# A change to a kernel

A Trainium2 kernel in raw Bass. Each change is traced through the code before it is run; then its result is given, and at the end why.

## The inputs

From the reference program:

~~~python
kernel_name = 'mk_decoder_postln_d1_seqx_r8_6158b8'
~~~

The reference program's inputs, by name, type and shape:

~~~text
x: float32 [32, 64, 128]
ctx_1024: float32 [32, 64, 128]
L0_attn_in_proj_w: float32 [384, 128]
L0_attn_in_proj_b: float32 [384]
L0_attn_out_proj_w: float32 [128, 128]
L0_attn_out_proj_b: float32 [128]
L0_xattn_Wq: float32 [128, 128]
L0_xattn_bq: float32 [128]
L0_xattn_Wk: float32 [128, 128]
L0_xattn_bk: float32 [128]
L0_xattn_Wv: float32 [128, 128]
L0_xattn_bv: float32 [128]
L0_xattn_Wo: float32 [128, 128]
L0_xattn_bo: float32 [128]
L0_ffn_sW1: float32 [1, 128, 512]
L0_ffn_sb1: float32 [1, 512]
L0_ffn_sW2: float32 [1, 512, 128]
L0_ffn_sb2: float32 [1, 128]
L0_ffn_rW1: float32 [15, 128, 256]
L0_ffn_rb1: float32 [15, 256]
L0_ffn_rW2: float32 [15, 256, 128]
L0_ffn_rb2: float32 [15, 128]
L0_ffn_gW: float32 [128, 15]
L0_ffn_gb: float32 [15]
~~~

## The kernel

This version passes the check below. Parts that the changes do not touch are left out, as marked.

~~~python
from contextlib import ExitStack
import concourse.bass as bass
from concourse import mybir
F32 = mybir.dt.float32
I32 = mybir.dt.int32
BF16 = mybir.dt.bfloat16
ALU = mybir.AluOpType
ACT = mybir.ActivationFunctionType
AX_X = mybir.AxisListType.X
P = 128
E = 128
S, B = 32, 64
T = S * B
NG = T // P
# ... lines 15 to 17 left out
OCT = 4
PAIRS = 4
EPS = 1e-5
W_Q, W_K, W_V, W_O, X_Q, X_K, X_V, X_O = (i * E for i in range(8))
C_ID = 0
C_HG = 128
C_H4 = 132
C_N2 = 136
C_PAR = 138
C_TRI = 140
C_POS = C_TRI + P
C_END = C_POS + 1
# ... lines 30 to 34 left out
TOPK = 3
EW = FE + 2 * E + 2
ROOM = T + P
NT = (TOPK * T + NE * (P - 1)) // P
# ... lines 39 to 42 left out
SOON = (NC - 1) * 4 * TOPK
NB = 8
NS = 5
XW = E + 2
ROWS = NE * ROOM + P
K_IOTA, K_BASE, K_T, K_TP, K_J = 0, NE, 2 * NE, 2 * NE + TABLE, 2 * NE + 2 * TABLE
K_L = K_J + T // P
K_FIRST = K_L + NE * NE
K_RUN = K_FIRST + NE
K_END = K_RUN + RUNS + 1
def build(nc, x_t, x_n, ctx_k, ctx_v, w_pack, c_pack, b_col, b_row, e_w, e_b2, g_w, g_b, k_row, dst_rows, out):
    v_scr = nc.dram_tensor("v_scr", [T, E], F32).ap()
    x1_scr = nc.dram_tensor("x1_scr", [T, E], F32).ap()
    x_srt = nc.dram_tensor("x_srt", [ROWS, XW], F32).ap()
    y_tok = nc.dram_tensor("y_tok", [NT * P + TOPK * T, E], F32).ap()
    with ExitStack() as ctx:
        def sb(name, shape, dt=F32):
            return ctx.enter_context(nc.sbuf_tensor(name, shape, dt))
        def sem(name):
            return ctx.enter_context(nc.semaphore(name))
        psum = ctx.enter_context(nc.psum_tensor("psum", [P, 8 * 512], F32))
        bank = [psum[:, 512 * i:512 * i + 512] for i in range(8)]
        weights = sb("weights", [P, 8 * E])
        consts = sb("consts", [P, C_END])
        bias_cols = sb("bias_cols", [P, 3])
# ... lines 68 to 74 stand in the diff
        ctxT_k = sb("ctxT_k", [P, OCT, 4, P])
        ctxT_v = sb("ctxT_v", [P, OCT, 4, P])
        v_rows = sb("v_rows", [P, NG, E])
        v_blocks = sb("v_blocks", [P, B, E])
        q_heads = sb("q_heads", [P, 2, 16, 128])
        k_heads = sb("k_heads", [P, 2, 4, 512])
        maxes = sb("maxes", [P, 2, 16], BF16)
        probs = sb("probs", [P, 3, 512])
        prob_sums = sb("prob_sums", [P, 2, 16])
        inv_sums = sb("inv_sums", [P, 2, 16])
        turned_room = sb("turned_room", [P, 2048])
        x1_pre = sb("x1_pre", [P, 2, 4, E])
        bn1 = sb("bn1", [P, 2, 4, 6])
        mean_var1 = sb("mean_var1", [P, 2, 4, 2])
        rstd1 = sb("rstd1", [P, 2, 4])
        k_heads2 = sb("k_heads2", [P, 2, OCT, 512])
        v_pairs = sb("v_pairs", [P, NP, 8, 2, 16])
        maxes2 = sb("maxes2", [P, 2, B], BF16)
        prob_sums2 = sb("prob_sums2", [P, 2, B])
        inv_sums2 = sb("inv_sums2", [P, 2, B])
        bn2 = sb("bn2", [P, 2, 4, 6])
        mean_var2 = sb("mean_var2", [P, 2, 4, 2])
        rstd2 = sb("rstd2", [P, 2, 4])
        nmean2 = sb("nmean2", [P, 2, 4])
# ... lines 99 to 104 left out
        ones = sb("ones", [P, P], BF16)
        pad = sb("pad", [P, XW])
        route_in = sb("route_in", [P, 4, NE + 8])
        route_exp = sb("route_exp", [P, 4, NE + TOPK])
        chosen = sb("chosen", [P, NG, NE], BF16)
        chosen_sum = sb("chosen_sum", [P, NE])
        carry = sb("carry", [P, NC + 1, NE], BF16)
        y_rows = sb("y_rows", [P, TABLE], I32)
        slot = sb("slot", [P, NG * TOPK], mybir.dt.uint32)
        ends = sb("ends", [P, NE], I32)
        totals = sb("totals", [P, NL, NE])
        more_sum = sb("more_sum", [P, NL + 1, NE])
        run_end = sb("run_end", [P, NL, NE])
        run_over = sb("run_over", [P, RUNS + 2])
        run_data = sb("run_data", [P, 2, RUNS + 1])
        tile_data = sb("tile_data", [P, 32])
        t_data = sb("t_data", [P, 32], I32)
        used_f = sb("used_f", [1, TABLE])
        done_count = sb("done_count", [1, 2])
        t_late = sb("t_late", [1, NB], I32)
        t_landed = sb("t_landed", [1, 2, NB], I32)
        logit_sum = sb("logit_sum", [P, NG])
        top_experts = sb("top_experts", [P, 4, 8], mybir.dt.uint32)
        x1 = x_rows
# ... lines 129 to 134 stand in the diff
        bn3 = probs[:, 2, 0:NG * 6].rearrange("p (g a) -> p g a", g=NG)
        mean_var3 = probs[:, 2, NG * 6:NG * 8].rearrange("p (g a) -> p g a", g=NG)
        rstd3 = probs[:, 2, NG * 8:NG * 9]
        nmean3 = probs[:, 2, NG * 9:NG * 10]
        var_eps3 = probs[:, 2, NG * 10:NG * 11]
        newton3 = probs[:, 2, NG * 11:NG * 12]
        selected = probs[:, 0, 0:4 * TOPK * NE].rearrange("p (a b) -> p a b", b=NE)
        one_hot = probs[:, 0, 256:256 + 4 * TOPK * NE].rearrange("p (g k e) -> p g k e", g=4, k=TOPK)
        gates = probs[:, 1, 0:NG * (NE + 1)].rearrange("p (g e) -> p g e", g=NG)
        ctx_room = expert_w[:, 0:6, 0:512]
        ctx_row, kT, v_turned = ctx_room[:, 0:2, :], ctx_room[:, 2:4, :], ctx_room[:, 4:6, :]
        x1T_room = xT
        x1T_out = x1T_room.rearrange("p (o l c t n) -> p c n l t o", o=OCT, l=4, c=NC, t=16, n=2)
        q_heads2 = q_heads_room.rearrange("p (a b h) -> p a b h", a=2, h=4)
        probs2 = k_heads_room[:, 0:3072].rearrange("p (a b) -> p a b", a=3)
        o_rowsT = k_heads_room[:, 3072:4096].rearrange("p (a b) -> p a b", a=2)
        out_cols = turned_room[:, :].rearrange("p (a b) -> p a b", a=2)
        out_rows = v_rows[:, :, :].rearrange("p g e -> p (g e)").rearrange("p (a b) -> p a b", a=2)
        o = NG * TOPK * XW
        q_row = v_blocks_room[:, o:o + 512]
        qT = v_blocks_room[:, o + 512:o + 1536].rearrange("p (a b) -> p a b", a=2)
        payloads = v_blocks_room[:, 0:NG * TOPK * XW].rearrange("p (g k e) -> p g k e", g=NG, k=TOPK)
        x2 = payloads[:, :, 0, 0:E]
        acc = x_rows
        ctx_kv_room = k_heads2[:, :, :, :].rearrange("p a o m -> p (a o m)")
        v_pairs_room = v_pairs[:, :, :, :, :].rearrange("p g a b c -> p (g a b c)")
        b2_blocks = v_pairs_room[:, 0:8 * E].rearrange("p (h a) -> p h a", h=2)
        routed_y = [q_heads_room[:, 0:2048].rearrange("p (g e) -> p g e", e=E),
                    q_heads_room[:, 2048:4096].rearrange("p (g e) -> p g e", e=E),
                    ctxT_v[:, :, :, :].rearrange("p o a b -> p (o a b)").rearrange("p (g e) -> p g e", e=E)]
        x2T = ctxT_k[:, :, :, :].rearrange("p o a b -> p (o a b)")
        gatesT = ctx_kv_room[:, 3072:3072 + 2 * P].rearrange("p (a b) -> p a b", a=2)
        h_shared = [xT[:, :].rearrange("p (a b c) -> p a b c", a=2, b=2),
                    turned_room[:, :].rearrange("p (a b c) -> p a b c", a=2, b=2)]
        table_room = k_heads_room[:, 0:RUNS * NE]
        stage = ctx_kv_room[:, 0:NS * EW].rearrange("p (a b) -> p a b", a=NS)
        x_tile = k_heads_room[:, 0:NB * XW].rearrange("p (a b) -> p a b", a=NB)
        o = NB * XW
        x_tileT = k_heads_room[:, o:o + 2 * P].rearrange("p (a b) -> p a b", a=2)
        o += 2 * P
        h_tile = k_heads_room[:, o:o + 4 * P].rearrange("p (a f b) -> p a f b", a=2, f=2)
        o += 4 * P
# ... lines 177 to 183 stand in the diff
        s_const = sem("s_const")
        s_xT = [sem(f"s_xT{c}") for c in range(NC)]
        s_x_rows = sem("s_x_rows")
        s_prep = sem("s_prep")
        s_x_biased = sem("s_x_biased")
        s_bias_rows = sem("s_bias_rows")
        s_v_zero = sem("s_v_zero")
        s_v_proj = sem("s_v_proj")
        s_v_rows = sem("s_v_rows")
        s_v_stored = [sem(f"s_v_stored{c}") for c in range(NC)]
        s_v_blocks = [sem(f"s_v_blocks{c}") for c in range(NC)]
        s_q_proj = sem("s_q_proj")
        s_k_proj = sem("s_k_proj")
        s_q_heads = sem("s_q_heads")
        s_k_heads = sem("s_k_heads")
        s_scores = sem("s_scores")
        s_maxes = sem("s_maxes")
        s_shifted = sem("s_shifted")
        s_exps = sem("s_exps")
        s_inv_sums = sem("s_inv_sums")
        s_probs = sem("s_probs")
        s_probs_turned = sem("s_probs_turned")
        s_head_psum = sem("s_head_psum")
        s_head_out = sem("s_head_out")
        s_attn_proj = sem("s_attn_proj")
# ... lines 209 to 265 left out
        s_k_heads2 = sem("s_k_heads2")
# ... lines 267 to 306 left out
        def reload_y(queue, c):
            for k in range(TOPK):
                queue.dma_start(routed_y[k][:, 4 * c:4 * c + 4, :],
                                y_tok[NT * P:NT * P + TOPK * T, :].rearrange("(k p g) e -> k p g e", g=NG, p=P)[k][:, 4 * c:4 * c + 4, :]
# ... lines 311 to 322 left out
        def _(sp):
# ... lines 324 to 334 left out
            def v_by_batch(c):
                sp.wait_ge(s_v_stored[c], 16)
                for g in range(4):
                    src = v_scr.rearrange("(b t) e -> t b e", t=S)[:, 16 * c:16 * c + 16, 32 * g:32 * g + 32]
# ... lines 339 to 360 left out
            sp.wait_ge(s_k_heads2, OCT)
# ... lines 362 to 409 left out
            landed = landed_by(1, TOPK * T // P)
# ... lines 411 to 423 left out
        def _(pe):
            pe.wait_ge(s_const, 48)
            def proj_v(c):
# ... lines 427 to 429 left out
                for j in range(4):
                    g = 4 * c + j
                    mm = pe.matmul(bank[6 + c % 2][:, E * j:E * j + E], xT[:, P * g:P * g + P], weights[:, W_V:W_V + E],
                                   start=True, stop=True)
                mm.then_inc(s_v_proj, 1)
            bank0_reader = [None]
            def bank0_free():
                if bank0_reader[0]:
                    pe.wait_ge(*bank0_reader[0])
            def proj_q(c):
                pe.wait_ge(s_xT[c], 16)
                bank0_free()
                bank0_reader[0] = (s_q_heads, c + 1)
                pe.matmul(bank[0][:, :], weights[:, W_Q:W_Q + E], xT[:, 512 * c:512 * c + 512],
                          start=True, stop=True).then_inc(s_q_proj, 1)
            def proj_k(c):
                pe.wait_ge(s_xT[c], 16)
                if c >= 1:
                    pe.wait_ge(s_k_heads, c)
                pe.matmul(bank[1][:, :], weights[:, W_K:W_K + E], xT[:, 512 * c:512 * c + 512],
                          start=True, stop=True).then_inc(s_k_proj, 1)
            def scores(g):
                c, j = g // 4, g % 4
                if g == 0:
                    pe.wait_ge(s_prep, 2)
                pe.wait_ge(s_q_heads, c + 1)
                pe.wait_ge(s_k_heads, c + 1)
                if g >= 2:
# ... lines 458 to 465 stand in the diff
                pe.matmul(bank[2 + g % 2][:, :], neg_id[:, :], maxes[:, g % 2, :].unsqueeze(2).broadcast_to([P, 16, 32]),
                          start=False, stop=True, skip_group_check=True).then_inc(s_shifted, 1)
            def weighted(g):
                pe.wait_ge(s_probs_turned, g + 1)
                pe.wait_ge(s_v_blocks[g // 4], 64)
                if g >= 2:
                    pe.wait_ge(s_head_out, g - 1)
                for b in range(4):
                    for h in range(4):
                        o = 128 * b + 32 * h
                        mm = pe.matmul(bank[4 + g % 2][32 * h:32 * h + 32, 32 * b:32 * b + 32],
                                       v_blocks[:, 4 * g + b, h:E:4], probs_turned[:, g % 2, o:o + 32],
                                       start=True, stop=True)
                mm.then_inc(s_head_psum, 1)
            def out_proj(g):
                c, j = g // 4, g % 4
                pe.wait_ge(s_head_out, g + 1)
                if g == 0:
                    pe.wait_ge(s_v_rows, NC)
                if j == 0 and c >= 2:
                    pe.wait_ge(s_x1T, c - 1)
                pe.matmul(bank[6 + c % 2][:, E * j:E * j + E], head_out[:, g % 2, :], weights[:, W_O:W_O + E],
                          start=True, stop=True).then_inc(s_attn_proj, 1)
            def proj_ctx(i):
# ... lines 490 to 504 left out
                for j in range(4):
                    mm = pe.matmul(bk[:, E * j:E * j + E], src[:, o, j, :], weights[:, w:w + E], start=True, stop=True)
                mm.then_inc(s_ctx_proj, 1)
            def x1_turned(c):
# ... lines 509 to 511 left out
                for j in range(4):
                    pe.wait_ge(s_x1, 4 * c + j + 1)
                    bk = bank[LAST_BANK[j] if c == NC - 1 else 6 + c % 2]
                    mm = pe.transpose(bk[:, P * j:P * j + P], x1_pre[:, c % 2, j, :], ident)
                    if j == 3 or c == NC - 1:
                        mm.then_inc(s_x1_turned, 1)
            def proj_cq(o):
                if o == 0:
                    pe.wait_ge(s_q_heads, NC)
                    pe.wait_ge(s_k_heads, NC)
                    pe.wait_ge(s_ctx_row, CTX_EARLY - 1)
                    pe.wait_ge(s_exps, NG)
                    pe.wait_ge(s_head_out, NG)
                    pe.wait_ge(s_x1T, NC)
                if o >= 1:
                    pe.wait_ge(s_q_row, o)
                for j in range(4):
                    mm = pe.matmul(bank[4][:, E * j:E * j + E], x1T_room[:, 512 * o + P * j:512 * o + P * j + P],
                                   weights[:, X_Q:X_Q + E], start=True, stop=True)
                mm.then_inc(s_cq_proj, 1)
            def scores2(p):
                o, m = p // PAIRS, 2 * (p % PAIRS)
                if o == 0:
                    pe.wait_ge(s_q_first, 1 if p == 0 else 2)
                    pe.wait_ge(s_q_first_v, 1 if p == 0 else 2)
                else:
                    pe.wait_ge(s_q_heads2, o)
                pe.wait_ge(s_k_heads2, o + 1)
                if p >= 2:
                    pe.wait_ge(s_exps2, p - 1)
                for r in range(2):
                    for a in range(2):
                        for n in range(2):
                            cols = slice(64 * (m + n), 64 * (m + n) + 64)
                            mm = pe.matmul(bank[2 * (p % 2) + a][64 * n:64 * n + 64, 256 * r:256 * r + 256],
                                           k_heads2[64 * a:64 * a + 64, r, o, cols], q_heads2[64 * a:64 * a + 64, o % 2, cols, :],
                                           start=(r == 0), stop=False, skip_group_check=True)
                mm.then_inc(s_scores2, 1)
            def subtract_max2(p):
                pe.wait_ge(s_maxes2, p + 1)
                for k in range(2):
                    mm = pe.matmul(bank[2 * (p % 2) + k], neg_id[:, :], maxes2[:, p % 2, :].unsqueeze(1).unsqueeze(3).broadcast_to([P, 2, B, 4]),
                                   start=False, stop=True, skip_group_check=True)
                mm.then_inc(s_shifted2, 1)
            def weighted2(p):
                pe.wait_ge(s_probs2, p + 1)
                pe.wait_ge(s_v_pairs, p // PAIRS + 1)
                if p >= 2:
                    pe.wait_ge(s_out_cols, p - 1)
                pr = probs2[:, p % 3, :].rearrange("p (t h j) -> p h j t", h=2, j=8)
                for b in range(2):
                    for q in range(4):
                        j = 2 * q + b
                        mm = pe.matmul(bank[6 + p % 2][32 * q:32 * q + 32, 128 * b:128 * b + 128],
                                       v_pairs[:, p, j, :, :].rearrange("p a b -> p (a b)"), pr[:, :, j, :],
                                       start=True, stop=True)
                mm.then_inc(s_out_psum, 1)
            chain_reader = {4: (s_q_row, OCT), 5: (s_ctx_row, 2 * OCT)}
            def chain_bank(c, reader):
                b = CHAIN_BANK[c]
                if b in chain_reader:
                    pe.wait_ge(*chain_reader[b])
                chain_reader[b] = reader
                return bank[b]
            def orow_turned(c):
                pe.wait_ge(s_out_rows, c + 1)
                bk = chain_bank(c, (s_o_rowsT, c + 1))
                for h in range(2):
                    for n in range(2):
                        j = 2 * n + h
                        r = 512 * h + 256 * n + P * h
                        mm = pe.transpose(bk[:, P * j:P * j + P], out_rows[:, c % 2, r:r + P], ident)
                mm.then_inc(s_o_turned, 1)
            def out_proj2(c):
                bk = chain_bank(c, (s_ln2, 4 * c + 1))
                for j in range(4):
                    mm = pe.matmul(bk[:, E * j:E * j + E], o_rowsT[:, c % 2, P * j:P * j + P], weights[:, X_O:X_O + E],
                                   start=True, stop=True)
                mm.then_inc(s_cross_proj, 1)
            def x2_turned(c):
                pe.wait_ge(s_x2, 4 * c + 4)
                bk = chain_bank(c, (s_x2T, c + 1))
                for j in range(4):
                    mm = pe.transpose(bk[:, P * j:P * j + P], x2[:, 4 * c + j, :], ident)
                mm.then_inc(s_x2_turned, 1)
            def logits(c):
                bk = chain_bank(c, (s_logits_shifted, 2 * c + 1))
                for j in range(4):
                    g = 4 * c + j
                    mm = pe.matmul(bk[:, 16 * j:16 * j + NE], x2T[:, P * g:P * g + P], router_w[:, :], start=True, stop=True)
                mm.then_inc(s_logits, 1)
            def ranks(c):
                pe.wait_ge(s_chosen, c + 1)
                bk = chain_bank(c, (s_selected, c + 1))
                for j in range(4):
# ... lines 607 to 610 left out
                    mm = pe.matmul(o, ones[:, :], carry[:, c, :], start=False, stop=True)
                if c == NC - 1:
                    mm = pe.matmul(bk[:, 64:64 + NC * NE], ones[:, :], carry[:, 1:NC + 1, :].rearrange("p c e -> p (c e)"), start=True, stop=True)
                mm.then_inc(s_ranks, 1)
# ... lines 615 to 631 left out
            def shared_out(c, j):
                if j == 0:
# ... lines 634 to 643 left out
                    pe.matmul(bank[SHARED_BANK[c]][:, :], gatesT[:, c // 2, :], b2_blocks[:, c % 2, :], start=True, stop=False,
                              skip_group_check=True)
                o = bank[SHARED_BANK[c]][:, E * j:E * j + E]
                for k in range(2 * c, 2 * c + 2):
                    for a in range(2):
                        mm = pe.matmul(o, h_shared[c % 2][:, k % 2, a, P * j:P * j + P],
                                       expert_w[:, NE + k % 2, FE + E * a:FE + E * a + E], start=False,
                                       stop=(k % 2 == 1 and a == 1), skip_group_check=True)
                if j == 3:
                    mm.then_inc(s_shared_out, 1)
# ... lines 654 to 840 left out
            def tile_in(t):
# ... lines 842 to 845 left out
                for a in range(2):
                    mm = pe.matmul(bank[2 + t % 2][:, P * a:P * a + P], tile_weights(t)[:, P * a:P * a + P],
                                   x_tileT[:, t % 2, :], start=True, stop=True)
                mm.then_inc(s_tile_psum, 1)
            def tile_out(t):
# ... lines 851 to 853 left out
                for a in range(2):
                    mm = pe.matmul(bank[6 + t % 2][:, 0:E], h_tile[:, t % 2, a, :],
                                   tile_weights(t)[:, FE + E * a:FE + E * a + E], start=(a == 0), stop=(a == 1))
                mm.then_inc(s_tile_out, 1)
            pe.wait_ge(s_h_shared, 4 * NC)
            pe.wait_ge(s_ends, 2)
            pe.wait_ge(s_slots, NC)
            for i in range(NT + 2):
                if i < NT:
                    tile_turned(i)
                if 1 <= i < NT + 1:
                    tile_in(i - 1)
                if i == 2:
                    pe.wait_ge(s_acc, 2)
                    pe.wait_ge(s_gatesT, 2)
                if i >= 2:
                    tile_out(i - 2)
                if i in SHARED_TILES:
                    shared_out(NC - 1, SHARED_TILES.index(i))
        @block.scalar
        def _(act):
            act.dma_start(consts[:, :], c_pack).then_inc(s_const, 16)
            act.dma_start(bias_cols[:, :], b_col).then_inc(s_const, 16)
            act.dma_start(bias_rows[:, :], b_row.partition_broadcast(P)).then_inc(s_bias_rows, 16)
            act.dma_start(router_w[:, :], g_w).then_inc(s_small, 16)
# ... lines 879 to 893 stand in the diff
                    act.wait_ge(s_scores, 4 * (c - 1))
                for h in range(4):
                    a = act.activation(k_heads[:, c % 2, h, :], bank[1][:, :], ACT.Identity, bias=bias_k_masked[:, h:h + 1],
                                       scale=m_h4[:, h:h + 1])
                a.then_inc(s_k_heads, 1)
            def exps(g):
                act.wait_ge(s_shifted, g + 1)
                if g >= 3:
                    act.wait_ge(s_probs_turned, g - 2)
                act.activation(probs[:, g % 3, :], bank[2 + g % 2][:, :], ACT.Exp, scale=SCALE1).then_inc(s_exps, 1)
            def u_out(g):
                act.wait_ge(s_head_psum, g + 1)
                if g >= 2:
                    act.wait_ge(s_attn_proj, g - 1)
                act.activation(head_out[:, g % 2, :], bank[4 + g % 2][:, 0:P], ACT.Identity,
                               bias=bias_cols[:, 2:3]).then_inc(s_head_out, 1)
            act.wait_ge(s_const, 48)
            act.mul(neg_id[:, :], ident, -1.0).then_inc(s_prep, 1)
            act.wait_ge(s_prep, 2)
            def v_out(c):
                act.wait_ge(s_v_proj, c + 1)
                act.copy(v_rows[:, 4 * c:4 * c + 4, :].rearrange("p g e -> p (g e)"), bank[6 + c % 2][:, :]).then_inc(s_v_rows, 1)
            def x1T_by_octet(c):
                if c == NC - 1:
                    for j in range(4):
                        act.wait_ge(s_x1_turned, c + j + 1)
                        a = act.copy(x1T_out[:, c, :, j, :, :],
                                     bank[LAST_BANK[j]][:, P * j:P * j + P].rearrange("p (t o n) -> p n t o", t=16, o=OCT))
                    a.then_inc(s_x1T, 1)
                    return
                act.wait_ge(s_x1_turned, c + 1)
                for n in range(2):
                    a = act.copy(x1T_out[:, c, n, :, :, :],
                                 bank[6 + c % 2].rearrange("p (l t o n) -> p n l t o", l=4, t=16, o=OCT)[:, n, :, :, :])
                a.then_inc(s_x1T, 1)
            def k_masked2(o):
                act.wait_ge(s_ctx_turned, 2 * o + 1)
                for r in range(2):
                    a = act.activation(k_heads2[:, r, o, :].rearrange("p (m i j) -> p m i j", m=8, i=4),
                                       kT[:, o % 2, :].rearrange("p (j i m) -> p m i j", j=16, i=4), ACT.Copy,
                                       scale=m_par[:, r:r + 1])
                a.then_inc(s_k_heads2, 1)
            def v_apart(o):
                act.wait_ge(s_ctx_turned, 2 * o + 2)
                for k in range(2):
                    src = v_turned[:, o % 2, :].rearrange("p (k d h i) -> p k i h d", k=2, d=D, h=2)[:, k, :, :, :]
                    for n in range(2):
                        dst = v_pairs[:, 4 * o + 2 * k:4 * o + 2 * k + 2, :, n, :].rearrange("p m j (h d) -> p (m j) h d", d=D)
                        a = act.activation(dst, src, ACT.Copy, scale=m_n2[:, n:n + 1])
                a.then_inc(s_v_pairs, 1)
            def q_masked2(o, heads):
                act.wait_ge(s_q_turned, o + 1)
                if o >= 2:
                    act.wait_ge(s_scores2, PAIRS * (o - 1))
                for h in heads:
                    a = act.activation(q_heads2[:, o % 2, :, h].rearrange("p (m t) -> p m t", m=8),
                                       qT[:, o % 2, :].rearrange("p (t m) -> p m t", m=8), ACT.Copy, scale=m_h4[:, h:h + 1])
                if h == 3:
                    a.then_inc(s_q_heads2, 1)
            def q_masked_first(ms):
                act.wait_ge(s_q_turned, 1)
                for h in range(2):
                    a = act.activation(q_heads2[:, 0, 64 * ms.start:64 * ms.stop, h].rearrange("p (m t) -> p m t", t=B),
                                       qT[:, 0, :].rearrange("p (t m) -> p m t", m=8)[:, ms, :], ACT.Copy, scale=m_h4[:, h:h + 1])
                a.then_inc(s_q_first, 1)
            def exps2(p):
                act.wait_ge(s_shifted2, p + 1)
                if p >= 3:
                    act.wait_ge(s_out_psum, p - 2)
                act.activation(probs2[:, p % 3, :].rearrange("p (t g x) -> p g t x", g=4, x=4),
                               psum[:, 1024 * (p % 2):1024 * (p % 2) + 1024].rearrange("p (g t x) -> p g t x", g=4, x=4),
                               ACT.Exp, scale=SCALE2).then_inc(s_exps2, 1)
            def u2_out(p):
# ... lines 967 to 971 left out
                for b in range(2):
                    a = act.copy(dst[:, b, j, :, :, :],
                                 bank[6 + p % 2][:, 128 * b:128 * b + 128].rearrange("p (h j i) -> p h j i", h=2, j=16))
                a.then_inc(s_out_cols, 1)
            def x2T_out(c):
                act.wait_ge(s_x2_turned, c + 1)
                act.copy(x2T[:, 512 * c:512 * c + 512], bank[CHAIN_BANK[c]]).then_inc(s_x2T, 1)
            def x2_apply(c):
                act.wait_ge(s_nmean2, c + 1)
                for j in range(4):
                    act.activation(x2[:, 4 * c + j, :], x2_pre[:, c % 2, j, :], ACT.Identity, bias=nmean2[:, c % 2, j:j + 1],
                                   scale=rstd2[:, c % 2, j:j + 1]).then_inc(s_x2, 1)
            def exp_logits(c):
                act.wait_ge(s_logits_shifted, 2 * c + 2)
                act.activation(route_exp[:, :, :], route_exp[:, :, :], ACT.Exp).then_inc(s_logit_exps, 1)
            def payload(c):
                act.wait_ge(s_x2, 4 * c + 4)
                for k in range(1, TOPK):
                    act.copy(payloads[:, 4 * c:4 * c + 4, k, 0:E], x2[:, 4 * c:4 * c + 4, :]).then_inc(s_payloads, 1)
            def orT_out(c):
                act.wait_ge(s_o_turned, c + 1)
                if c >= 2:
                    act.wait_ge(s_cross_proj, c - 1)
                act.copy(o_rowsT[:, c % 2, :], bank[CHAIN_BANK[c]]).then_inc(s_o_rowsT, 1)
            def gates_out(h):
                act.wait_ge(s_gates_turned, h + 1)
                act.copy(gatesT[:, h, :], bank[7][:, P * h:P * h + P]).then_inc(s_gatesT, 1)
            def shared_gelu(k):
                for a in range(2):
                    act.wait_ge(s_shared_psum, 2 * k + a + 1)
                    if k == 2 and a == 0:
                        act.wait_ge(s_out_rows, OCT)
                    if k >= 4 and a == 0:
# ... lines 1005 to 1012 stand in the diff
            exps(1)
            v_out(1)
            exps(2)
            v_out(2)
# ... lines 1017 to 1023 stand in the diff
            v_out(3)
            k_masked(2)
            u_out(2)
            exps(6)
            exps(7)
            k_masked2(1)
# ... lines 1030 to 1036 stand in the diff
            exps(10)
            k_masked(3)
            exps(11)
            u_out(6)
            u_out(7)
            exps(12)
            u_out(8)
            v_apart(1)
            exps(13)
            u_out(9)
            x1T_by_octet(0)
            u_out(10)
            exps(14)
            u_out(11)
            exps(15)
            u_out(12)
            x1T_by_octet(1)
            u_out(13)
            u_out(14)
            u_out(15)
            x1T_by_octet(2)
            x1T_by_octet(3)
            k_masked2(2)
            q_masked_first(slice(0, 2))
            q_masked_first(slice(2, 8))
# ... lines 1062 to 1135 left out
            for i in range(NT + 1):
# ... lines 1137 to 1140 left out
                if i < NT:
# ... lines 1142 to 1144 left out
                        act.wait_ge(s_tile_out, t - 1)
                    for a in range(2):
                        ins = act.activation(h_tile[:, t % 2, a, :], bank[2 + t % 2][:, P * a:P * a + P], ACT.Gelu,
                                             bias=tile_weights(t)[:, EW - 2 + a:EW - 1 + a])
                    ins.then_inc(s_h_tile, 1)
                if i >= 1:
                    t = i - 1
                    act.wait_ge(s_tile_out, t + 1)
                    if t >= NB:
                        act.wait_ge(s_y_scattered[t % NB], 16 * (t // NB))
                    act.activation(y_tile[:, t % NB, :], bank[6 + t % 2][:, 0:E], ACT.Copy,
                                   scale=x_tile[:, t % NB, E:E + 1]).then_inc(s_y_tile, 1)
            def applied3(first, count, half):
                act.wait_ge(s_nmean3, half)
                for g in range(first, first + count):
                    act.activation(acc[:, g, :], acc[:, g, :], ACT.Identity, bias=nmean3[:, g:g + 1],
                                   scale=rstd3[:, g:g + 1]).then_inc(s_final, 1)
            applied3(4 * (NC - 2), 4, 2)
            root3(NC - 1, NC)
            applied3(NG - 2, 2, 3)
            act.wait_ge(s_final, 6)
            act.wait_ge(s_final_v, 4 * (NC - 2) + 2)
            store(act, NC - 1, range(PAIRS // 2, PAIRS))
        @block.vector
# ... lines 1169 to 1175 stand in the diff
                dve.wait_ge(s_k_proj, 1)
                for h in range(4):
                    ins = dve.tensor_scalar(k_heads[:, 0, h, :], bank[1][:, :], m_h4[:, h:h + 1], bias_k_masked[:, h:h + 1],
                                            ALU.mult, ALU.add)
                ins.then_inc(s_k_heads, 1)
            def ctx_out(i):
                o, h = i // 2, i % 2
                if i == 0:
                    dve.wait_ge(s_bias_rows, 16)
                dve.wait_ge(s_ctx_proj, i + 1)
                if i >= 2:
                    dve.wait_ge(s_ctx_turned, i - 1)
                bk = bank[0] if i < CTX_EARLY - 1 else bank[5]
                if h == 0:
                    dve.tensor_tensor(ctx_row[:, 0, :].rearrange("p (j h d) -> p j h d", j=16, h=4),
                                      bk.rearrange("p (h j d) -> p j h d", h=4, j=16),
                                      bias_rows[:, R_XK:R_XK + E].rearrange("p (j d) -> p j d", d=D).unsqueeze(2)
                                      .broadcast_to([P, 16, 4, D]), ALU.add).then_inc(s_ctx_row, 1)
                else:
                    dve.tensor_tensor(ctx_row[:, 1, :].rearrange("p (k d j) -> p k d j", k=2, d=D),
                                      bk.rearrange("p (k j d) -> p k d j", k=2, d=D),
                                      bias_rows[:, R_XV:R_XV + 2 * E].rearrange("p (j d) -> p d j", d=D).unsqueeze(1)
                                      .broadcast_to([P, 2, D, 32]), ALU.add).then_inc(s_ctx_row, 1)
            def ctx_turned(i):
                o, h = i // 2, i % 2
                dve.wait_ge(s_ctx_row, i + 1)
                if o >= 2:
                    if h == 0:
                        dve.wait_ge(s_k_heads2, o - 1)
                    else:
                        dve.wait_ge(s_v_pairs, o - 1)
                dve.transpose((kT, v_turned)[h][:, o % 2, :], ctx_row[:, h, :]).then_inc(s_ctx_turned, 1)
            def row_max(g):
                dve.wait_ge(s_scores, g + 1)
                if g >= 2:
                    dve.wait_ge(s_shifted, g - 1)
                with nc.allow_low_precision(reason="any shift near the maximum serves the softmax"):
                    dve.tensor_reduce(maxes[:, g % 2, :], bank[2 + g % 2][:, :].rearrange("p (a t) -> p a t", t=S),
                                      AX_X, ALU.max).then_inc(s_maxes, 1)
            def row_sum(g):
                dve.wait_ge(s_exps, g + 1)
                dve.tensor_reduce(prob_sums[:, g % 2, :], probs[:, g % 3, :].rearrange("p (a t) -> p a t", t=S),
# ... lines 1218 to 1244 left out
            def ln1_apply(c):
                dve.wait_ge(s_rstd1, 2 * (c + 1))
                for j in range(4):
                    dve.tensor_scalar(x1_pre[:, c % 2, j, :], x1_pre[:, c % 2, j, :], mean_var1[:, c % 2, j, 0:1],
                                      rstd1[:, c % 2, j:j + 1], ALU.subtract, ALU.mult).then_inc(s_x1, 1)
            def q_out(o):
                dve.wait_ge(s_cq_proj, o + 1)
                if o >= 1:
                    dve.wait_ge(s_q_turned, o)
                dve.tensor_tensor(q_row.rearrange("p (j h d) -> p j h d", j=16, h=4),
                                  bank[4].rearrange("p (h j d) -> p j h d", h=4, j=16),
                                  bias_rows[:, R_XQ:R_XQ + E].rearrange("p (j d) -> p j d", d=D).unsqueeze(2)
                                  .broadcast_to([P, 16, 4, D]), ALU.add).then_inc(s_q_row, 1)
# ... lines 1258 to 1265 left out
            def q_masked_first(ms):
                dve.wait_ge(s_q_turned, 1)
                for h in range(2, 4):
                    ins = dve.tensor_scalar(q_heads2[:, 0, 64 * ms.start:64 * ms.stop, h].rearrange("p (m t) -> p m t", t=B),
                                            qT[:, 0, :].rearrange("p (t m) -> p m t", m=8)[:, ms, :], m_h4[:, h:h + 1],
                                            None, ALU.mult)
                ins.then_inc(s_q_first_v, 1)
            def o_turned(o):
# ... lines 1274 to 1276 left out
                for h in range(2):
                    half = slice(512 * h, 512 * h + 512)
# ... lines 1279 to 1314 left out
            def ln2_mean(c):
                dve.wait_ge(s_rstd2, c + 1)
                dve.scalar_tensor_tensor(out=nmean2[:, c % 2, :], in0=mean_var2[:, c % 2, :, 0], scalar=-1.0,
                                         in1=rstd2[:, c % 2, :], op0=ALU.mult, op1=ALU.mult).then_inc(s_nmean2, 1)
# ... lines 1319 to 1347 left out
            def route_slots(c):
                dve.wait_ge(s_ranks, c + 1)
                dve.tensor_tensor(selected[:, :, :].rearrange("p (g k) e -> p g k e", k=TOPK), one_hot[:, :, :, :],
                                  bank[CHAIN_BANK[c]][:, 0:64].rearrange("p (g e) -> p g e", e=16)[:, :, 0:NE]
                                  .unsqueeze(2).broadcast_to([P, 4, TOPK, NE]), ALU.mult).then_inc(s_selected, 1)
# ... lines 1353 to 1355 left out
            def route_gates(c):
# ... lines 1357 to 1361 left out
                dve.tensor_tensor(gate, route_exp[:, :, NE:NE + TOPK], lsc.unsqueeze(2).broadcast_to([P, 4, TOPK]),
                                  ALU.mult).then_inc(s_payload_gates, 1)
                routed(dve.tensor_tensor(route_in[:, :, 0:NE], route_exp[:, :, 0:NE], lsc.unsqueeze(2).broadcast_to([P, 4, NE]), ALU.mult))
                dve.tensor_tensor(gates[:, 4 * c:4 * c + 4, 0:NE], route_in[:, :, 0:NE], chosen[:, 4 * c:4 * c + 4, :],
                                  ALU.mult).then_inc(s_gates, 1)
            def router_ready():
                dve.tensor_copy(tri[:, :], consts[:, C_TRI:C_TRI + P]).then_inc(s_router_ready, 1)
# ... lines 1369 to 1379 left out
                dve.tensor_scalar(carry[:, 0, :], row_consts[:, K_BASE:K_BASE + NE], 1.0 / P, None, ALU.mult).then_inc(s_router_ready, 1)
# ... lines 1381 to 1384 left out
            def shared_result(c):
                dve.wait_ge(s_shared_out, c + 1)
                dve.scalar_tensor_tensor(out=acc[:, 4 * c:4 * c + 4, :],
                                         in0=x2[:, 4 * c:4 * c + 4, :], scalar=2.0,
                                         in1=bank[SHARED_BANK[c]].rearrange("p (g e) -> p g e", e=E),
                                         op0=ALU.mult, op1=ALU.add).then_inc(s_acc, 1)
# ... lines 1391 to 1463 left out
            q_out(0)
            q_turned(0)
            ctx_turned(5)
            q_masked_first(slice(0, 2))
            q_out(1)
            q_masked_first(slice(2, 8))
# ... lines 1470 to 1475 left out
            q_out(2)
# ... lines 1477 to 1485 left out
            q_out(3)
# ... lines 1487 to 1542 left out
            NJ = T // P - 1
# ... lines 1544 to 1550 left out
            for c in range(NL):
                ins = dve.tensor_tensor(by_expert[:, c, :, :], totals[:, c, :].unsqueeze(1).broadcast_to([P, NE, NE]),
                                        row_consts[:, K_L:K_FIRST].rearrange("p (e j) -> p e j", j=NE), ALU.mult)
            routed(ins)
            routed(dve.tensor_reduce(more_sum[:, 1:NL + 1, :], by_expert, AX_X, ALU.add))
            dve.tensor_scalar(used_f[:, 0:NB], row_consts[0:1, K_T:K_T + NB], more_sum[0:1, 1, NE - 1:NE],
                              float(16 * (TOPK * NG - SOON)), ALU.is_ge, ALU.mult)
# ... lines 1558 to 1563 left out
            routed(dve.scalar_tensor_tensor(out=run_data[:, 0, 0:RUNS].rearrange("p (c e) -> p c e", c=NL), in0=totals[:, :, :],
                                            scalar=float(P), in1=row_consts[:, K_BASE:K_BASE + NE].unsqueeze(1)
                                            .broadcast_to([P, NL, NE]), op0=ALU.mult, op1=ALU.add))
            routed(dve.tensor_tensor(run_over[:, 0:RUNS + 1], run_over[:, 0:RUNS + 1], run_over[:, 1:RUNS + 2], ALU.subtract))
            routed(dve.tensor_tensor(run_data[:, :, :], run_data[:, :, :],
                                     run_over[:, 0:RUNS + 1].unsqueeze(1).broadcast_to([P, 2, RUNS + 1]), ALU.mult))
            routed(dve.tensor_reduce(tile_data[:, 0:2], run_data[:, :, :], AX_X, ALU.add))
            routed(dve.scalar_tensor_tensor(out=tile_data[:, 0:1], in0=place, scalar=float(P), in1=tile_data[:, 0:1],
                                            op0=ALU.mult, op1=ALU.add))
# ... lines 1573 to 1598 left out
            def tiles_landed():
                routed(dve.tensor_copy(done_count[:, :], more_sum[0:1, NL - 1:NL + 1, NE - 1]))
                for n in range(2):
                    routed(dve.tensor_scalar(used_f[:, :], row_consts[0:1, K_T:K_T + TABLE], done_count[:, n:n + 1], 16.0,
                                             ALU.is_lt, ALU.mult))
# ... lines 1604 to 1632 left out
            def sum_mean(c0, c1, root):
                gs = slice(4 * c0, 4 * c1)
                dve.wait_ge(s_rstd3, root)
                routed(dve.scalar_tensor_tensor(out=newton3[:, gs], in0=var_eps3[:, gs], scalar=-0.5, in1=rstd3[:, gs],
                                                op0=ALU.mult, op1=ALU.mult))
                routed(dve.tensor_tensor(newton3[:, gs], newton3[:, gs], rstd3[:, gs], ALU.mult))
                routed(dve.scalar_tensor_tensor(out=rstd3[:, gs], in0=newton3[:, gs], scalar=1.5, in1=rstd3[:, gs],
                                                op0=ALU.add, op1=ALU.mult))
                dve.scalar_tensor_tensor(out=nmean3[:, gs], in0=mean_var3[:, gs, 0], scalar=-1.0,
                                         in1=rstd3[:, gs], op0=ALU.mult, op1=ALU.mult).then_inc(s_nmean3, 1)
            def sum_applied(first, count, root):
                dve.wait_ge(s_nmean3, root)
                for g in range(first, first + count):
                    dve.tensor_scalar(acc[:, g, :], acc[:, g, :], rstd3[:, g:g + 1], nmean3[:, g:g + 1],
                                      ALU.mult, ALU.add).then_inc(s_final_v, 1)
# ... lines 1648 to 1678 left out
        def _(pool):
# ... lines 1680 to 1685 left out
            def normalise(g):
                pool.wait_ge(s_inv_sums, 2 * (g + 1))
                pool.tensor_tensor(probs[:, g % 3, :].rearrange("p (a t) -> p a t", t=S),
                                   probs[:, g % 3, :].rearrange("p (a t) -> p a t", t=S),
                                   inv_sums[:, g % 2, :].unsqueeze(2).broadcast_to([P, 16, S]), ALU.mult).then_inc(s_probs, 1)
# ... lines 1691 to 1695 left out
            def normalise2(p):
                pool.wait_ge(s_inv_sums2, 2 * (p + 1))
                pool.tensor_tensor(probs2[:, p % 3, :].rearrange("p (t h) -> p t h", t=B),
                                   probs2[:, p % 3, :].rearrange("p (t h) -> p t h", t=B),
                                   inv_sums2[:, p % 2, :].unsqueeze(2).broadcast_to([P, B, 16]), ALU.mult).then_inc(s_probs2, 1)
# ... lines 1701 to 1775 left out
def layout(inputs):
# ... lines 1777 to 1781 left out
    w_in = f("L0_attn_in_proj_w").T
    a = {}
    a["x_t"] = x.transpose(2, 1, 0).reshape(E, T)
# ... lines 1785 to 1790 left out
    w_o = f("L0_attn_out_proj_w").T.reshape(4, 4, D, E).transpose(1, 0, 2, 3).reshape(E, E)
# ... lines 1792 to 1815 left out
    a["k_row"] = np.concatenate([e, ROOM * e, t, P * t, P * np.arange(T // P),
                                 (e[None, :] <= e[:, None]).ravel(), ROOM * e + P, np.tile(e, NL), [NE]]).astype(np.float32)
    rows = NT * P + np.arange(TOPK)[None, None, :] * T + np.arange(NG)[None, :, None] + NG * p[:, None, None]
    a["dst_rows"] = np.concatenate([rows.reshape(P, NG * TOPK), P * t[None, :] + p[:, None]], axis=1).astype(np.int32)
    return {k: np.ascontiguousarray(v) for k, v in a.items()}
def kernel(**inputs):
# ... lines 1822 to 1828 left out
    out = nc.dram_tensor("out", (S, B, E), F32, kind="ExternalOutput").ap()
# ... lines 1830 to 1832 left out
~~~

## The check

Each version is built for the chip and then run in the instruction-level simulator with its race detector on. The run must end, and the outputs must be finite and agree with the reference within bounds. A version can fail by a data race, a semaphore race, a deadlock, NaN or inf, wrong values, a read of memory that it has not written, or a refusal by the build. The simulator fills memory that was never written with NaN and refuses most reads of bytes that still belong to an earlier tile. The race detector takes semaphore waits and drains, with what follows from them, as order. Queue order serves between TensorE's matmuls and transposes, except in the row-tile case below; on another engine it does not order a compute instruction's write after an earlier compute instruction's read, whatever the distance. It also counts as data races, when nothing orders them, two engines on one PSUM bank and 32-partition quadrant, reads included; two matmuls from different row tiles of one tiling mode into one bank and quadrant; and two Pool instructions in which different Q7 cores both read or both write the same 16 partitions, the cores being counted from each operand's start partition. A wait on an engine's compute instruction covers its earlier compute instructions. Most reads of SBUF or PSUM bytes last written under another tensor's name are refused, padding included.

## Change 1, to the kernel above

~~~diff
--- before.py
+++ after.py
@@ -68,7 +68,6 @@
         bias_rows = sb("bias_rows", [P, R_END])
         neg_id = sb("neg_id", [P, P], BF16)
         bias_k_masked = sb("bias_k_masked", [P, 4])
-        bias_q_masked = sb("bias_q_masked", [P, 4])
         minus_half = sb("minus_half", [P, 4])
         xT = sb("xT", [P, T])
         x_rows = sb("x_rows", [P, NG, E])
@@ -129,6 +128,7 @@
         probs_turned = turned_room[:, 0:1024].rearrange("p (a b) -> p a b", a=2)
         head_out = turned_room[:, 1024:1024 + 2 * P].rearrange("p (a b) -> p a b", a=2)
         q_heads_room = q_heads[:, :, :, :].rearrange("p a b c -> p (a b c)")
+        q_cols = q_heads_room[:, 0:T]
         k_heads_room = k_heads[:, :, :, :].rearrange("p a b c -> p (a b c)")
         v_blocks_room = v_blocks[:, :, :].rearrange("p b e -> p (b e)")
         x2_pre = x1_pre
@@ -156,6 +156,7 @@
         payloads = v_blocks_room[:, 0:NG * TOPK * XW].rearrange("p (g k e) -> p g k e", g=NG, k=TOPK)
         x2 = payloads[:, :, 0, 0:E]
         acc = x_rows
+        k_cols2 = k_heads2[:, 0, :, :]
         ctx_kv_room = k_heads2[:, :, :, :].rearrange("p a o m -> p (a o m)")
         v_pairs_room = v_pairs[:, :, :, :, :].rearrange("p g a b c -> p (g a b c)")
         b2_blocks = v_pairs_room[:, 0:8 * E].rearrange("p (h a) -> p h a", h=2)
@@ -177,8 +178,6 @@
         y_tile = k_heads_room[:, o:o + NB * E].rearrange("p (a b) -> p a b", a=NB)
         ident = consts[:, C_ID:C_ID + P]
         m_n2 = consts[:, C_N2:C_N2 + 2]
-        m_hg = consts[:, C_HG:C_HG + 4]
-        m_par = consts[:, C_PAR:C_PAR + 2]
         m_h4 = consts[:, C_H4:C_H4 + 4]
         place = consts[:, C_POS:C_POS + 1]
         s_const = sem("s_const")
@@ -458,8 +457,10 @@
                     pe.wait_ge(s_exps, g - 1)
                 for b in range(4):
                     o = 128 * j + 32 * b
-                    mm = pe.matmul(bank[2 + g % 2][:, 128 * b:128 * b + 128], q_heads[:, c % 2, 4 * j + b, :],
-                                   k_heads[:, c % 2, :, o:o + 32], start=(b == 0), stop=False, skip_group_check=True)
+                    for k in range(4):
+                        rows = slice(32 * k, 32 * k + 32)
+                        mm = pe.matmul(bank[2 + g % 2][rows, 128 * b:128 * b + 128], q_cols[rows, 512 * c + o:512 * c + o + 32],
+                                       k_heads[rows, c % 2, :, o:o + 32], start=(b == 0), stop=False, skip_group_check=True)
                 mm.then_inc(s_scores, 1)
             def subtract_max(g):
                 pe.wait_ge(s_maxes, g + 1)
@@ -544,7 +545,8 @@
                         for n in range(2):
                             cols = slice(64 * (m + n), 64 * (m + n) + 64)
                             mm = pe.matmul(bank[2 * (p % 2) + a][64 * n:64 * n + 64, 256 * r:256 * r + 256],
-                                           k_heads2[64 * a:64 * a + 64, r, o, cols], q_heads2[64 * a:64 * a + 64, o % 2, cols, :],
+                                           k_cols2[64 * a + 32 * r:64 * a + 32 * r + 32, o, cols],
+                                           q_heads2[64 * a + 32 * r:64 * a + 32 * r + 32, o % 2, cols, :],
                                            start=(r == 0), stop=False, skip_group_check=True)
                 mm.then_inc(s_scores2, 1)
             def subtract_max2(p):
@@ -879,15 +881,9 @@
             act.dma_start(router_b[:, :], g_b.partition_broadcast(P)).then_inc(s_small, 16)
             act.dma_start(row_consts[:, :], k_row.partition_broadcast(P)).then_inc(s_small, 16)
             act.dma_start(result_rows[:, :], dst_rows).then_inc(s_small, 16)
-            def q_masked(c):
+            def q_out(c):
                 act.wait_ge(s_q_proj, c + 1)
-                if c >= 2:
-                    act.wait_ge(s_scores, 4 * (c - 1))
-                for h in range(4):
-                    a = act.activation(q_heads[:, c % 2, :, 32 * h:32 * h + 32],
-                                       bank[0][:, :].rearrange("p (b s) -> p b s", s=S), ACT.Identity,
-                                       bias=bias_q_masked[:, h:h + 1], scale=m_hg[:, h:h + 1])
-                a.then_inc(s_q_heads, 1)
+                act.activation(q_cols[:, 512 * c:512 * c + 512], bank[0][:, :], ACT.Identity, bias=bias_cols[:, 0:1]).then_inc(s_q_heads, 1)
             def k_masked(c):
                 act.wait_ge(s_k_proj, c + 1)
                 if c >= 2:
@@ -928,11 +924,8 @@
                 a.then_inc(s_x1T, 1)
             def k_masked2(o):
                 act.wait_ge(s_ctx_turned, 2 * o + 1)
-                for r in range(2):
-                    a = act.activation(k_heads2[:, r, o, :].rearrange("p (m i j) -> p m i j", m=8, i=4),
-                                       kT[:, o % 2, :].rearrange("p (j i m) -> p m i j", j=16, i=4), ACT.Copy,
-                                       scale=m_par[:, r:r + 1])
-                a.then_inc(s_k_heads2, 1)
+                act.copy(k_cols2[:, o, :].rearrange("p (m i j) -> p m i j", m=8, i=4),
+                         kT[:, o % 2, :].rearrange("p (j i m) -> p m i j", j=16, i=4)).then_inc(s_k_heads2, 1)
             def v_apart(o):
                 act.wait_ge(s_ctx_turned, 2 * o + 2)
                 for k in range(2):
@@ -1005,8 +998,8 @@
                         act.wait_ge(s_shared_out, k // 2 - 1)
                     act.activation(h_shared[k // 2 % 2][:, k % 2, a, :], shared_bank(k, a), ACT.Gelu,
                                    bias=expert_w[:, NE + k % 2, EW - 2 + a:EW - 1 + a]).then_inc(s_h_shared, 1)
-            q_masked(0)
-            q_masked(1)
+            q_out(0)
+            q_out(1)
             v_out(0)
             exps(0)
             k_masked(1)
@@ -1017,7 +1010,7 @@
             k_masked2(0)
             exps(3)
             exps(4)
-            q_masked(2)
+            q_out(2)
             u_out(0)
             exps(5)
             u_out(1)
@@ -1030,7 +1023,7 @@
             u_out(3)
             v_apart(0)
             exps(8)
-            q_masked(3)
+            q_out(3)
             u_out(4)
             u_out(5)
             exps(9)
@@ -1169,7 +1162,6 @@
         def _(dve):
             dve.memset(v_blocks[:, 0:B // 2, :].rearrange("p b e -> p (b e)"), 0.0).then_inc(s_v_zero, 1)
             dve.wait_ge(s_const, 48)
-            dve.tensor_scalar(bias_q_masked[:, :], m_hg, bias_cols[:, 0:1], None, ALU.mult)
             dve.tensor_scalar(bias_k_masked[:, :], m_h4, bias_cols[:, 1:2], None, ALU.mult).then_inc(s_prep, 1)
             def k_masked_first():
                 dve.wait_ge(s_prep, 2)
~~~

### Trace

1. The hunks, in order.
- `bias_q_masked` is removed.
- `q_cols` is a new view of `q_heads_room[:, 0:T]`, shape [128, 2048].
- `k_cols2` is a new view of `k_heads2[:, 0, :, :]`, shape [128, 4, 512].
- The views `m_hg` and `m_par` are removed.
- `scores(g)`: each full-array matmul becomes four matmuls, k = 0..3, on `rows = slice(32 * k, 32 * k + 32)` for the output and both operands; banks 2 and 3, `s_scores`.
- `scores2(p)`: the operands shrink from 64 partitions at `64 * a` to 32 partitions at `64 * a + 32 * r`; the output slice is unchanged; banks 0 to 3, `s_scores2`.
- `q_masked` becomes `q_out`: one activation from bank 0 into `q_cols`; the wait on `s_scores` is dropped; `s_q_heads` gets 1 per call.
- `k_masked2`: two masked activations become one `act.copy` into `k_cols2`; `s_k_heads2` gets 1 per call.
- Four call sites are renamed to `q_out(0)` to `q_out(3)`.
- The VectorE line that wrote `bias_q_masked` is removed.

2. Views and names. `q_heads` holds 2 × 16 × 128 = 4096 floats per partition, so `q_cols` is its first half. Both new views belong to the old tensors, so writers and readers use the same tensor names. SBUF use shrinks by one small tensor.

3. `q_out(c)` and the dropped wait. The write goes to columns 0..511 for c = 0, 512..1023 for c = 1, and 1536..2047 for c = 3. Can `q_out(2)` overwrite what `scores` still reads? The old code reused slot `c % 2`. The new ranges are disjoint and each is written once, so there is no earlier reader to wait for. `scores(g)` reads columns `512 * c + o` onward after `pe.wait_ge(s_q_heads, c + 1)`: g = 0, b = 0 reads 0..31; g = 15, b = 3 has o = 480 and reads 2016..2047, written by `q_out(3)`. Bank 0 is entered after `act.wait_ge(s_q_proj, c + 1)` and released through `bank0_reader[0] = (s_q_heads, c + 1)`, with the count still 1 per chunk.

4. The new bias read. `q_out` reads `bias_cols[:, 0:1]`, written by DMA on `s_const`. ScalarE runs `act.wait_ge(s_const, 48)` before the first call. The third increment on `s_const` is in lines left out. The removed VectorE line carried no wait and no increment; `s_prep` still reaches 2 through `neg_id` and `bias_k_masked`.

5. Later use of the `q_heads` room. `q_heads2` aliases it. `q_masked_first` waits on `s_q_turned`, which comes from the chain starting at `proj_cq(0)`, and that waits `s_exps` at NG = 16. `exps(15)` follows `s_shifted` 16, so every `scores` matmul has finished. The definition of `q_turned` is left out.

6. Tiles in `scores(0)`. For b = 0 the four matmuls are:
- k = 0: operands on partitions 0..31, output bank 2 partitions 0..31, columns 0..127.
- k = 1: operands on 32..63, output on 32..63.
- k = 2 and k = 3: 64..95 and 96..127.

The stationary operand is [32, 32] and the moving one [32, 4, 32], which gives 128 columns. The Trainium skill, "TensorE: Matmul & The Clock Gate", takes the row tile from the operands' start partition and the column tile from the output's, at 0, 32, 64 or 96; all four are legal. Do two row tiles meet in one bank and quadrant? Row tile k writes only quadrant k, for every b, and every g on the same bank keeps that pairing. The check counts a race only for the same bank and quadrant, so this loop is clear. `start=(b == 0)` clears each quadrant once, before b = 1..3 write fresh columns, and `subtract_max` then adds onto set bits after `s_maxes`.

7. Tiles in `scores2` before the change. For p = 0 the operands start at `64 * a`, and the bank is `2 * (p % 2) + a`. Row tile 0 writes bank 0, row tile 64 writes bank 1, for both r. Each bank sees a single row tile, so queue order was enough.

8. Tiles in `scores2(0)` after the change, in issue order, with m = 0:
- r = 0, a = 0, n = 0: rows 0..31, bank 0, partitions 0..63, columns 0..255.
- r = 0, a = 0, n = 1: rows 0..31, bank 0, partitions 64..127.
- r = 0, a = 1, n = 0 and 1: rows 64..95, bank 1.
- r = 1, a = 0, n = 0: rows 32..63, bank 0, partitions 0..63, columns 256..511.
- r = 1, a = 0, n = 1: rows 32..63, bank 0, partitions 64..127.
- r = 1, a = 1, n = 0 and 1: rows 96..127, bank 1.

All eight have a [32, 64] stationary operand and a [32, 64, 4] moving one, 256 columns, so they share one tiling mode.

9. Does anything order r = 0 against r = 1? The first and fifth matmuls come from row tiles 0 and 32, and both write bank 0, quadrants 0 and 1. The waits `s_q_first`, `s_q_first_v`, `s_q_heads2`, `s_k_heads2` and `s_exps2` all stand above `for r in range(2)`. The single `mm.then_inc(s_scores2, 1)` stands after the loop. Only queue order lies between the two, and the check excludes queue order across row tiles. Disjoint columns do not help: the Trainium skill, "PSUM — Partial Sum Buffer", says that different row tiles may not access one bank at the same time, that software must synchronise them, and that guarding goes by bank and quadrant rather than address. The same pair appears on bank 1 with row tiles 64 and 96. A middle trip, p = 7, repeats it on banks 2 and 3, as does the last, p = 15. This is a PSUM bank conflict on every trip.

10. `k_masked2(o)`. The copy writes all 128 partitions and 512 columns of `k_cols2[:, o, :]` after `s_ctx_turned` reaches `2 * o + 1`. `scores2` reads it after `pe.wait_ge(s_k_heads2, o + 1)`; the last read, p = 15, n = 1, has m = 6 and columns 448..511 of o = 3. The release of `kT` through `dve.wait_ge(s_k_heads2, o - 1)` keeps its count.

11. The half `k_heads2[:, 1]` is no longer written by `k_masked2`. It is columns 2048..4095 of `ctx_kv_room`, where `gatesT` (3072..3327) and part of `stage` lie. `gatesT` is written by `gates_out` before `shared_out` reads it; the waits for that read and the writers of `stage` are partly left out. These uses come after `scores2(0)`.

12. Values. Slicing 32 rows equals the old masking only if `m_hg` and `m_par` select exactly those row blocks. Their contents are in lines left out.

13. Weighing. The first `scores` loop keeps each row tile in its own quadrant, and the semaphore counts are unchanged, so the run should reach cross-attention. There `scores2(0)` puts two row tiles of one mode into bank 0, quadrants 0 and 1, with no wait between them, on every schedule. Wrong values from a mask mismatch are only possible and would show at the end. The forecast is a data race on PSUM bank 0 at the first r = 1 matmul of `scores2(0)`.

Verdict before the run: it fails with a data race (chance of passing: 4 in 100).

### Result

The version failed with a data race.

~~~text
PsumBankConflict: PSUM bank conflict (core 0): PE WRITE(psum) and the earlier PE WRITE(psum) both use PSUM bank 0, partitions 0-31, and nothing orders them: the earlier instruction is PE instruction #621 and engine PE is only synchronized with PE instructions through #612. PSUM collision: two Tensor Engine matmuls from different row tiles (stationary operands at SBUF partitions 0 and 32, tiling mode 32x64) write the same PSUM bank quadrant (partitions 0-63 and 0-63) without ordering. The PE array runs different row tiles of one tiling mode concurrently; on trn2 this is NRT error 1004 (PSUM_COLLISION) at 4 or more fp32 columns per matmul and silently wrong sums at 1-2 columns.
Prior Instruction I-1888 :  PE Matmult wait:S[s_k_heads2]>=1 out=[dt.float32@psum_set:[[4096, 64], [1, 256]]] in=[dt.float32@q_heads_set:[[4096, 32], [1, 256]], dt.float32@k_heads2_set:[[4096, 32], [1, 64]]] start_tensor_calc=True stop_tensor_calc=False tile_size=(32, 64) tile_position=(0, 0) 
Current Instruction I-1892 :  PE Matmult out=[dt.float32@psum_set+256:[[4096, 64], [1, 256]]] in=[dt.float32@q_heads_set+131072:[[4096, 32], [1, 256]], dt.float32@k_heads2_set+131072:[[4096, 32], [1, 64]]] start_tensor_calc=False stop_tensor_calc=False tile_size=(32, 64) tile_position=(32, 0) 
~~~

## Trying a fix

Step 9 found this fault: prior I-1888 is row tile 0 and current I-1892 row tile 32 of mode 32x64, both on bank 0, partitions 0-63. PE instruction #621 lies beyond the covered #612. The repair puts a completion wait between r = 0 and r = 1.

~~~diff
--- before.py
+++ after.py
@@ -264,4 +264,5 @@
         s_ctx_turned = sem("s_ctx_turned")
         s_k_heads2 = sem("s_k_heads2")
+        s_scores2_half = sem("s_scores2_half")
         s_v_pairs = sem("s_v_pairs")
         s_x1_loaded = [sem(f"s_x1_loaded{c}") for c in range(NC)]
@@ -542,4 +543,6 @@
                     pe.wait_ge(s_exps2, p - 1)
                 for r in range(2):
+                    if r == 1:
+                        pe.wait_ge(s_scores2_half, p + 1)
                     for a in range(2):
                         for n in range(2):
@@ -549,5 +552,5 @@
                                            q_heads2[64 * a + 32 * r:64 * a + 32 * r + 32, o % 2, cols, :],
                                            start=(r == 0), stop=False, skip_group_check=True)
-                mm.then_inc(s_scores2, 1)
+                    mm.then_inc(s_scores2 if r == 1 else s_scores2_half, 1)
             def subtract_max2(p):
                 pe.wait_ge(s_maxes2, p + 1)
~~~

The last r = 0 matmul raises the new semaphore to p + 1, and the wait on it covers the three before it, so row tiles 32 and 96 start after tiles 0 and 64 have ended. `s_scores2` still rises once per call, and each later increment follows the previous wait. The new risks are the semaphore total, which rests on left-out lines, and a hidden mismatch between `m_par` and the row blocks. Both look small. Chance of passing: 86 in 100.

The patched version passed the check.

The run confirms that a completion wait between r = 0 and r = 1 removes the conflict, on all four banks, for the check; the patched version was not run on a chip. The patch cures the fault and keeps the 32-row slices. It gives up the overlap of the two r halves, and bank 0's second half also waits for bank 1's first. One wait per bank, with its own increment, would order less. A wait between the halves was also not the only possible repair: keeping a single row tile per bank, as the 64-row operands did, leaves no such pair. The forecast's doubt about the semaphore total was a guess at left-out lines.

## Why change 1 failed

The rule stands in the message and in the Trainium skill, "PSUM — Partial Sum Buffer": different row tiles may not use one bank and quadrant at once without synchronisation. Before the change the 64-row operands made the row tile depend on `a` alone, as the bank does within one call.

A chip would likely raise the collision error too, since each of these matmuls is 256 columns wide. This kernel on a chip: not run.

The trace in hindsight. Step 9 decided it, on the listing of step 8. Steps 7, 8 and 9 hold.

The patched version keeps `q_cols`, `q_out`, `k_cols2`, the four-tile `scores` loop and the 32-row slices of `scores2`. So for the check the open points of steps 4 and 5 close, the row blocks match `m_hg` and `m_par` in step 12, and the half that step 11 leaves unwritten does no harm. The pairs of step 9 on banks 1, 2 and 3 are likely faults that the message does not name; the same wait separates them. Steps 4, 5, 11 and 12 rested on left-out lines.

To carry over. When masked operands of a matmul are replaced by narrower partition slices, list row tile, bank and quadrant for every matmul of the loop. Two row tiles of one tiling mode in one bank and quadrant need a semaphore wait or a drain that orders them, even at disjoint columns.
